# Key transposition for the seventh step of each group moved from the PE to the DVE-and-DRAM route, with the engine programs reordered around it

A Trainium2 kernel in raw Bass, reviewed for correctness before it was run.

## The reference

~~~python
import numpy as np
import jax
import jax.numpy as jnp
def _softmax(x, axis=-1):
    return jax.nn.softmax(x, axis=axis)
def _gelu(x):
    return jax.nn.gelu(x, approximate=True)
def _silu(x):
    return jax.nn.silu(x)
def _sigmoid(x):
    return jax.nn.sigmoid(x)
def _layernorm(x, axis=-1, eps=1e-05):
    m = jnp.mean(x, axis=axis, keepdims=True)
    v = jnp.var(x, axis=axis, keepdims=True)
    return (x - m) / jnp.sqrt(v + eps)
def _scatter_add(tgt, idx, src, axis=0):
    return tgt.at[idx].add(src)
def _segment_sum(src, seg, n):
    return jax.ops.segment_sum(src, seg, n)
kernel_name = 'mk_prb_d1_jaxref_r8_c0c512'
def setup_inputs(seed: int=0):
    np.random.seed(seed)
    _w = jnp.asarray
    def _L0_attn_setup():
        import jax, jax.numpy as jnp
        import numpy as np
        BATCH, SEQ, HIDDEN = (2, 512, 512)
        HEADS, HEAD_DIM, BLOCK = (32, 128, 32)
        LAYER_IDX, N_LAYERS = (1, 32)
        EPS = 1e-05
        def _decays():
            base = 1.0 / 2.0 ** (8.0 / HEADS)
            exponent = jnp.arange(HEADS, dtype=jnp.float32) + 1.0
            factor = 1.0 - LAYER_IDX / (N_LAYERS - 1 + 1e-05) + 1e-05
            slope = (base ** exponent * factor)[:, None, None]
            r = jnp.arange(BLOCK, dtype=jnp.float32) + 1.0
            q_decay = jnp.exp(-slope * r[:, None])
            k_decay = jnp.exp(-slope * (BLOCK - r)[:, None])
            diff = r[:, None] - r[None, :]
            diag = slope[None] * diff[None, None]
            diag = jnp.where(diag >= 0, -diag, -jnp.inf)
            diag_decay = jnp.exp(diag)
            block_decay = jnp.exp(-slope * BLOCK)
            return (q_decay, k_decay, diag_decay, block_decay)
        key = jax.random.key(seed)
        ks = jax.random.split(key, 5)
        s = 0.02
        return {'hidden_states': jax.random.normal(ks[0], (BATCH, SEQ, HIDDEN), jnp.float32), 'qkv_w': jax.random.normal(ks[1], (3 * HEADS * HEAD_DIM, HIDDEN), jnp.float32) * s, 'out_w': jax.random.normal(ks[2], (HIDDEN, HEADS * HEAD_DIM), jnp.float32) * s, 'gate_w': jax.random.normal(ks[3], (HEADS * HEAD_DIM, HIDDEN), jnp.float32) * s, 'norm_w': jnp.ones((HEADS * HEAD_DIM,), jnp.float32)}
    _L0_attn_in = _L0_attn_setup()
    def _L0_ffn_setup():
        import jax, jax.numpy as jnp
        import numpy as np
        R = 16
        NUM_EXPERTS = 8
        TOP_K = 2
        LORA_ALPHA = 32
        SCALING = LORA_ALPHA / R
        key = jax.random.key(seed)
        ks = jax.random.split(key, 6)
        d_in, d_out = (512, 512)
        x = jax.random.normal(ks[0], (4, 256, d_in), dtype=jnp.float32)
        W_base = jax.random.normal(ks[1], (d_out, d_in), dtype=jnp.float32) * 0.02
        b_base = jax.random.normal(ks[2], (d_out,), dtype=jnp.float32) * 0.02
        W_router = jax.random.normal(ks[3], (NUM_EXPERTS, d_in), dtype=jnp.float32) * 0.01
        A = jax.random.normal(ks[4], (NUM_EXPERTS, R, d_in), dtype=jnp.float32) * 0.02
        B = jax.random.normal(ks[5], (NUM_EXPERTS, d_out, R), dtype=jnp.float32) * 0.02
        return {'x': x, 'W_base': W_base, 'b_base': b_base, 'W_router': W_router, 'A': A, 'B': B}
    _L0_ffn_in = _L0_ffn_setup()
    _d = {'L0_attn_hidden_states': _L0_attn_in['hidden_states'], 'L0_attn_qkv_w': _L0_attn_in['qkv_w'], 'L0_attn_out_w': _L0_attn_in['out_w'], 'L0_attn_gate_w': _L0_attn_in['gate_w'], 'L0_attn_norm_w': _L0_attn_in['norm_w'], 'L0_ffn_W_base': _L0_ffn_in['W_base'], 'L0_ffn_b_base': _L0_ffn_in['b_base'], 'L0_ffn_W_router': _L0_ffn_in['W_router'], 'L0_ffn_A': _L0_ffn_in['A'], 'L0_ffn_B': _L0_ffn_in['B']}
    _x0 = _d['L0_attn_hidden_states']
    _d['L0_attn_hidden_states'] = jax.random.normal(jax.random.fold_in(jax.random.key(seed), 1), (2, 512, 512), dtype=_x0.dtype)
    del _x0
    return _d
def reference(L0_attn_hidden_states, L0_attn_qkv_w, L0_attn_out_w, L0_attn_gate_w, L0_attn_norm_w, L0_ffn_W_base, L0_ffn_b_base, L0_ffn_W_router, L0_ffn_A, L0_ffn_B):
    def _L0_attn_ref(hidden_states, qkv_w, out_w, gate_w, norm_w):
        import jax, jax.numpy as jnp
        import numpy as np
        BATCH, SEQ, HIDDEN = (2, 512, 512)
        HEADS, HEAD_DIM, BLOCK = (32, 128, 32)
        LAYER_IDX, N_LAYERS = (1, 32)
        EPS = 1e-05
        def _decays():
            base = 1.0 / 2.0 ** (8.0 / HEADS)
            exponent = jnp.arange(HEADS, dtype=jnp.float32) + 1.0
            factor = 1.0 - LAYER_IDX / (N_LAYERS - 1 + 1e-05) + 1e-05
            slope = (base ** exponent * factor)[:, None, None]
            r = jnp.arange(BLOCK, dtype=jnp.float32) + 1.0
            q_decay = jnp.exp(-slope * r[:, None])
            k_decay = jnp.exp(-slope * (BLOCK - r)[:, None])
            diff = r[:, None] - r[None, :]
            diag = slope[None] * diff[None, None]
            diag = jnp.where(diag >= 0, -diag, -jnp.inf)
            diag_decay = jnp.exp(diag)
            block_decay = jnp.exp(-slope * BLOCK)
            return (q_decay, k_decay, diag_decay, block_decay)
        b, s, _ = hidden_states.shape
        h, d, bs = (HEADS, HEAD_DIM, BLOCK)
        nb = s // bs
        q_decay, k_decay, diag_decay, block_decay = _decays()
        qkv = jax.nn.silu(hidden_states @ qkv_w.T)
        qkv = qkv.reshape(b, s, h, 3, d)
        q = jnp.moveaxis(qkv[:, :, :, 0], 2, 1)
        k = jnp.moveaxis(qkv[:, :, :, 1], 2, 1)
        v = jnp.moveaxis(qkv[:, :, :, 2], 2, 1)
        def to_blocks(x):
            return jnp.moveaxis(x.reshape(b, h, nb, bs, d), 2, 0)
        qb, kb, vb = (to_blocks(q), to_blocks(k), to_blocks(v))
        def step(kv, blk):
            cq, ck, cv = blk
            scores = jnp.einsum('bhnd,bhmd->bhnm', cq, ck) * diag_decay
            intra = jnp.einsum('bhnm,bhmd->bhnd', scores, cv)
            inter = jnp.einsum('bhnd,bhde->bhne', cq * q_decay, kv)
            kv_next = kv * block_decay + jnp.einsum('bhnd,bhne->bhde', ck * k_decay, cv)
            return (kv_next, intra + inter)
        kv0 = jnp.zeros((b, h, d, d), hidden_states.dtype)
        _, out_blocks = jax.lax.scan(step, kv0, (qb, kb, vb))
        attn = jnp.moveaxis(out_blocks, 0, 2)
        attn = attn.reshape(b, h, s, d).transpose(0, 2, 1, 3).reshape(b, s, h * d)
        xf = attn.astype(jnp.float32)
        xf = xf * jax.lax.rsqrt(jnp.mean(xf * xf, axis=-1, keepdims=True) + EPS)
        normed = norm_w * xf.astype(attn.dtype)
        gate = jax.nn.sigmoid(hidden_states @ gate_w.T)
        return gate * normed @ out_w.T
    def _L0_ffn_ref(x, W_base, b_base, W_router, A, B):
        import jax, jax.numpy as jnp
        import numpy as np
        R = 16
        NUM_EXPERTS = 8
        TOP_K = 2
        LORA_ALPHA = 32
        SCALING = LORA_ALPHA / R
        orig_shape = x.shape
        d_in = x.shape[-1]
        x_flat = x.reshape(-1, d_in)
        logits = x_flat @ W_router.T
        probs = jax.nn.softmax(logits, axis=-1)
        topk_probs, topk_idx = jax.lax.top_k(probs, TOP_K)
        topk_probs = topk_probs / jnp.sum(topk_probs, axis=-1, keepdims=True)
        onehot = jax.nn.one_hot(topk_idx, NUM_EXPERTS, dtype=x.dtype)
        combine = jnp.einsum('nk,nke->ne', topk_probs, onehot)
        h = jnp.einsum('nd,erd->ner', x_flat, A)
        hw = h * combine[:, :, None]
        expert_out = jnp.einsum('ner,eor->no', hw, B) * SCALING
        base_out = x_flat @ W_base.T + b_base
        out = base_out + expert_out
        return out.reshape(*orig_shape[:-1], W_base.shape[0])
    x = L0_attn_hidden_states
    xn = _layernorm(x, axis=-1)
    x = x + _L0_attn_ref(xn, L0_attn_qkv_w, L0_attn_out_w, L0_attn_gate_w, L0_attn_norm_w) + _L0_ffn_ref(xn, L0_ffn_W_base, L0_ffn_b_base, L0_ffn_W_router, L0_ffn_A, L0_ffn_B)
    return x
_drawn_inputs = setup_inputs
def setup_inputs(seed=0):
    import zlib
    import numpy as np
    out = dict(_drawn_inputs(seed))
    spreads = {'L0_attn_norm_w': (1.0, 0.2)}
    factors = {'L0_ffn_b_base': 3.786}
    for name, (base, spread) in spreads.items():
        noise = np.random.default_rng([zlib.crc32(name.encode()), seed]).standard_normal(out[name].shape)
        drawn = base * np.exp(spread * noise) if base else spread * noise
        out[name] = jnp.asarray(drawn.astype(out[name].dtype))
    for name, factor in factors.items():
        out[name] = (out[name] * factor).astype(out[name].dtype)
    return out
~~~

## The kernel before

This version passed the check below.

Parts that the change does not touch are left out, as marked.

~~~python
from contextlib import ExitStack
import concourse.bass as bass
from concourse import mybir
F32 = mybir.dt.float32
F32R = mybir.dt.float32r
ALU = mybir.AluOpType
ACT = mybir.ActivationFunctionType
AX = mybir.AxisListType
P = 128
BATCH, SEQ, HID = 2, 512, 512
HEADS, D = 32, 128
KC = HID // P
TB = SEQ // P
NTB = BATCH * TB
GH = 2
GROUPS = HEADS // GH
EXPERTS, RANK, TOP_K = 8, 16, 2
ER = EXPERTS * RANK
LORA_SCALING = 32 / RANK
EPS = 1e-5
CONSTS = 6
SGS = HEADS // 4
STEPS = 8
UNITS = 8
V1, V2, QK1, QK2, G23, QK3, QK0, G01 = range(UNITS)
LAST = -UNITS
NEXT = UNITS
EV = {LAST + QK0: -1, V1: 0, V2: 1, QK1: 2, QK2: 3, QK3: 4, QK0: 5}
HEAD_OF = {LAST + QK0: 0, QK1: 1, QK2: 2, QK3: 3, QK0: 4}
UNIT_OF_HEAD = (LAST + QK0, QK1, QK2, QK3)
PRODUCT = {1: (0, 0), 2: (1, 1), 3: (6, 2), 4: (2, 6), 5: (3, 3), 6: (4, 4), 7: (5, 5)}
PIECE_OF = {1: 1, 2: 3, 3: 4, 4: 3, 5: 2, 6: 2, 7: 2}
BANK_OF = {1: "p", 2: "p", 3: "r", 4: "q", 5: "r", 6: "q", 7: "q"}
ROW = {"p": 0, "r": 0, "q": 1, "x": 1}
COL = {"p": 0, "r": 1, "q": 0, "x": 1}
BANK_AT = {(0, 0): "p", (0, 1): "r", (1, 0): "q", (1, 1): "x"}
HALF = 2 * P
G_AT = (0, 1, 2, 0, 2, 1, 0, 2)
G_FREE = (-4, 0, 0, 4, 4, 8, 8, 12)
MOVED = (0, 1, 3, 4, 5, 7)
TURNED = (2, 6)
SLOPES = tuple(2.0 ** (-8.0 / HEADS * (h + 1)) * (1.0 - 1 / (32 - 1 + 1e-5) + 1e-5) for h in range(HEADS))
def at_least(eng, sem, value):
    if isinstance(value, int) and value <= 0:
        return
    eng.wait_ge(sem, value)
def unit(g, i):
    return UNITS * g + i
def turned_by_pe(g, s):
    return len(TURNED) * g + TURNED.index(s)
def ev(g, i):
    return 6 * g + EV[i]
def raw_full(g, k):
    return 32 * (5 * g + (k // 2 + 2))
def weights_in(g, i):
    return raw_full(g, RAW_OF[i])
RAW_OF = {V1: 0, V2: 1, QK1: 2, QK2: 3, G23: 5, QK3: 6, QK0: 7, G01: 9, NEXT + V1: 10, NEXT + V2: 11}
RAW_WO = (4, 8)
FFN_W = (160, 162, 163, 161)
FFN_B = 164
def build(nc, x, w_chunks, norm_w, a_router, b_base, slopes, out):
    x_tok = x.rearrange("b (t p) c -> p (b t) c", p=P)
    out_tok = out.rearrange("b (t p) c -> p (b t) c", p=P)
    near_dram = nc.dram_tensor("near_dram", (HEADS, P, 2 * P), F32, kind="Internal").ap()
    keys_dram = nc.dram_tensor("keys_dram", (2, P, D // 32, 64), F32, kind="Internal").ap()
    hw_dram = nc.dram_tensor("hw_dram", (P, NTB * P), F32, kind="Internal").ap()
    ctx = ExitStack()
    with ctx:
        def sb(name, shape, dt=F32, at=ctx):
            return at.enter_context(nc.sbuf_tensor(name, shape, dt))
        def bank(name, n=1):
            return ctx.enter_context(nc.psum_tensor(name, [P, n, 512], F32))
        def sem(name):
            return ctx.enter_context(nc.semaphore(name))
        k_fade = sb("k_fade", [P, 2, HEADS])
        rs = sb("rs", [P, 4, NTB])
        b_hi = sb("b_hi", [P, 3, 2, SEQ], F32R)
        b_lo = sb("b_lo", [P, 3, 2, SEQ], F32R)
        with ExitStack() as early:
            near = [sb(f"near{i}", [P, HEADS // 2, 2 * P], at=early) for i in range(2)]
        c_hi = sb("c_hi", [P, 4, 2, SEQ], F32R)
        c_lo = sb("c_lo", [P, 4, 2, SEQ], F32R)
        acc = sb("acc", [P, NTB, HID])
        w_hi = [sb(f"w_hi{i}", [P, 7, 256], F32R) for i in range(2)]
        w_lo = [sb(f"w_lo{i}", [P, 7, 256], F32R) for i in range(2)]
        raw = [sb(f"raw{i}", [P, 4, 256]) for i in range(2)]
        combo = sb("combo", [P, 4, 256])
        xs = sb("xs", [P, SEQ])
        ys = sb("ys", [P, SEQ])
        tanh_g = sb("tanh_g", [P, 4, SEQ])
# ... lines 91 to 93 left out
        fade = sb("fade", [P, HALF])
        keys_t = sb("keys_t", [P, 2, D])
        state_hi = sb("state_hi", [P, D], F32R)
        state_lo = sb("state_lo", [P, D], F32R)
        cross = k_blocks = sb("cross", [P, HALF])
        ident = sb("ident", [P, P])
        q_hi, q_lo, k_hi, k_lo, q_odd, k_all, y = ([None] * BATCH for _ in range(7))
        for b in range(BATCH):
            with ExitStack() as within:
# ... lines 103 to 195 left out
        k_turned, blocks_turned, k_faded, fades_now, state_made, shi_done, slo_done = (
            sem(n) for n in ("k_turned", "blocks_turned", "k_faded", "fades_now", "state_made", "shi_done", "slo_done"))
        keys_out, keys_in = ({s: sem(f"{n}{s}") for s in MOVED} for n in ("keys_out", "keys_in"))
        cross_ready, cross_made, att_whole = sem("cross_ready"), sem("cross_made"), sem("att_whole")
        att_ready, squared, summed, gated_done = sem("att_ready"), sem("squared"), sem("summed"), sem("gated_done")
        ghi_done, glo_done, out_ready, acc_done = sem("ghi_done"), sem("glo_done"), sem("out_ready"), sem("acc_done")
# ... lines 202 to 212 left out
        def even(cols):
            return cols.rearrange("p (a t n) -> p a t n", t=2, n=P)[:, :, 0, :]
        def odd(cols):
            return cols.rearrange("p (a t n) -> p a t n", t=2, n=P)[:, :, 1, :]
        @block.sync
        def _(sp):
            def load_rows(slot, first, second):
                for r, q in enumerate((first, second)):
                    sp.dma_start(raw[slot][:, 2 * r:2 * r + 2, :], w_chunks[bass.ds(q, 1)].rearrange("a p (c n) -> (a p) c n", c=2)).then_inc(raw_in[slot], 16)
            def load_v(slot, half, first, second, step):
                for r, (q, by) in enumerate(((first, step), (second, 3))):
                    sp.dma_start(raw[slot][:, 2 * r:2 * r + 2, :], w_chunks[bass.ds(q, 2, by)][:, :, half * 256:half * 256 + 256].rearrange("a p n -> p a n")).then_inc(raw_in[slot], 16)
            def load_base(slot, first, second):
                for c, q in enumerate((first, second)):
                    sp.dma_start(raw[slot][:, c:4:2, :], w_chunks[bass.ds(q, 1)].rearrange("a p (r n) -> (a p) r n", r=2)).then_inc(raw_in[slot], 16)
            def load_near(head):
                at_least(sp, odd_masked, 2 * head)
                at_least(sp, masked, 2 * head)
                sp.dma_start(table[:], near_dram[bass.ds(head, 1)].rearrange("a p n -> (a p) n")).then_inc(near_in, 16)
            def load_fade(head):
                at_least(sp, cross_made, 2 * head)
                sp.dma_start(fade[:], near_dram[bass.ds(head, 1), 0:1].rearrange("a p n -> (a p) n").to_broadcast([P, HALF])).then_inc(fade_in, 16)
            def move_keys(g, s):
                sp.wait_ge(blocks_turned, STEPS * g + s + 1)
                for i in range(D // 32):
                    sp.dma_start(keys_dram[MOVED.index(s) % 2, :, i, :].rearrange("(j t) n -> t j n", j=4),
                                 k_blocks[32 * i:32 * i + 32, :].rearrange("t (j n) -> t j n", j=4)).then_inc(keys_out[s], 16)
                sp.wait_ge(keys_out[s], 64 * g + 64)
                at_least(sp, state_made, STEPS * g + s)
                for a in range(2):
                    sp.dma_start(keys_t[:, a, :].rearrange("p (i c) -> p i c", c=32), keys_dram[MOVED.index(s) % 2, :, :, 32 * a:32 * a + 32]).then_inc(keys_in[s], 16)
            def load_y(u, b):
                sp.wait_ge(scored if u == 0 else cross_ready, STEPS * SGS - 1 + b)
                if b == 1:
                    sp.wait_ge(blocks_turned, STEPS * SGS)
                for t in (2 * u, 2 * u + 1):
                    sp.dma_start(y[b][:, t, :], x_tok[:, b * TB + t, :]).then_inc(y_in[b][u], 16)
            def unit_taken(g, i):
                sp.wait_ge(wlo[3], unit(g, i) + 1)
            for t in (0, 2):
                sp.dma_start(acc[:, t, :], x_tok[:, t, :]).then_inc(x_in[t], 16)
            load_rows(0, 0, 3)
            for t in range(TB, NTB):
                sp.dma_start(acc[:, t, :], x_tok[:, t, :]).then_inc(x_in[t], 16)
            load_rows(1, 4, 7)
            sp.dma_start(ar[:], a_router).then_inc(ar_in, 16)
            sp.dma_start(slope[:], slopes.rearrange("(a h) -> a h", a=1).to_broadcast([P, HEADS])).then_inc(slope_in, 16)
            sp.dma_start(norm[:], norm_w).then_inc(norm_in, 16)
            sp.wait_ge(first_qlo, 1)
            sp.wait_ge(first_wlo, 1)
            load_v(0, 0, 1, 11, 1)
            for i in range(2):
                if i == 1:
                    sp.wait_ge(first_wlo, 2)
                    load_v(1, 1, 1, 11, 1)
                sp.wait_ge(near_made, HEADS // 2 * (i + 1))
# ... lines 269 to 272 left out
            def body(g, first=False, final=False):
                move_keys(g, 0)
                unit_taken(g, V1)
                load_rows(0, 20 * g + 5, 20 * g + 6)
                unit_taken(g, V2)
                load_rows(1, 20 * g + 10, 20 * g + 12)
                move_keys(g, 1)
                load_near(4 * g + 1)
                unit_taken(g, QK1)
# ... lines 282 to 284 left out
                load_fade(4 * g + 1)
                move_keys(g, 3)
                if first:
                    sp.wait_ge(hwt_done, 2)
# ... lines 289 to 291 left out
                unit_taken(g, G23)
                if final:
                    load_base(1, FFN_W[0], FFN_W[2])
                else:
                    load_rows(1, 20 * g + 20, 20 * g + 22)
                load_near(4 * g + 2)
                move_keys(g, 4)
                if not final:
                    load_fade(4 * g + 2)
                unit_taken(g, QK3)
                if final:
                    sp.wait_ge(hw_out, 16)
                    sp.dma_start(raw[0][:, :, :].rearrange("p a n -> p (a n)"), hw_dram).then_inc(raw_in[0], 16)
                    load_fade(4 * g + 2)
                    sp.wait_ge(hwlo_done, 1)
                    sp.dma_start(raw[0][:, 0:2, :], w_chunks[FFN_B:FFN_B + 1].rearrange("a p (c n) -> (a p) c n", c=2)).then_inc(raw_in[0], 16)
                    sp.wait_ge(btlo_done, 1)
                load_rows(0, 20 * g + 18, 20 * g + 19)
                unit_taken(g, QK0)
                if final:
                    load_base(1, FFN_W[1], FFN_W[3])
                else:
                    load_rows(1, 20 * g + 23, 20 * g + 27)
                move_keys(g, 5)
                load_near(4 * g + 3)
                load_fade(4 * g + 3)
                if final:
                    load_y(0, 0)
                move_keys(g, 7)
                if not final:
                    sp.wait_ge(wolo, 2 * g + 2)
                    load_v(0, 0, 20 * g + 21, 20 * g + 31, 3)
                    unit_taken(g, G01)
                    load_v(1, 1, 20 * g + 21, 20 * g + 31, 3)
                    load_near(4 * g + 4)
                    load_fade(4 * g + 4)
            body(0, first=True)
            with sp.Fori(1, SGS - 1) as g:
                body(g)
            body(SGS - 1, final=True)
            sp.wait_ge(att_ready, STEPS * (SGS - 1) + 4)
            sp.dma_start(base_b[:], b_base.rearrange("(a h) -> a h", a=1).to_broadcast([P, HID])).then_inc(bias_in, 16)
            load_y(0, 1)
            load_y(1, 0)
            load_y(1, 1)
            for t in (0, 1, 2, 3, 4, 5, 6, 7):
                if t < TB:
                    sp.wait_ge(result_done, t + 1)
                    if t >= 2:
                        for c in "pq":
                            sp.wait_ge(free[c], unit(SGS - 1, G01) + 1)
# ... lines 343 to 352 left out
        def _(pool):
# ... lines 354 to 391 left out
            def body(g, first=False, final=False):
# ... lines 393 to 423 left out
                def add_square(s):
                    if first and s < 0:
                        return
                    N = STEPS * g + s
# ... lines 428 to 561 left out
        def _(act):
# ... lines 563 to 567 left out
            def units(g):
# ... lines 569 to 590 left out
                def silu(i, c):
# ... lines 592 to 598 left out
                    elif ROW[c] == 1:
                        at_least(act, scored, before(i, b))
                        s = 2 * (HEAD_OF[i] - 1) + b
                        if s in MOVED:
                            act.wait_ge(blocks_turned, STEPS * g + s + 1)
                        to, of = k_all[b][:], banks[c]
# ... lines 605 to 648 left out
            def body(g, first=False, final=False):
# ... lines 650 to 685 left out
                def probs(s):
                    N = STEPS * g + s
# ... lines 688 to 690 left out
                    copy(p_hi[:], score[:, :, 0:HALF]).then_inc(phi_done, 1)
                def keys(s):
                    N, h = STEPS * g + s, s // 2
                    act.wait_ge(fades_now, g + 1)
                    if s in MOVED:
                        act.wait_ge(keys_in[s], 32 * g + 32)
                        of = keys_t
                    else:
                        act.wait_ge(k_turned, turned_by_pe(g, s) + 1)
                        at_least(act, state_made, N)
                        of = side[:, 0:HALF].rearrange("p (t d) -> p t d", t=2)
                    copy(keys_t[:, 0, :], of[:, 0, :], scale=k_fade_now[:, 0, h:h + 1])
                    copy(keys_t[:, 1, :], of[:, 1, :], scale=k_fade_now[:, 1, h:h + 1]).then_inc(k_faded, 1)
                def state_high(s):
                    N = STEPS * g + s
# ... lines 706 to 708 left out
                def squares(s):
                    if first and s < 0:
                        return
                    N = STEPS * g + s
                    act.wait_ge(att_whole, N + 1)
                    at_least(act, summed, N)
                    act.activation(square[:], att, ACT.Square).then_inc(squared, 1)
                def gated_hi(s):
                    if first and s < 0:
                        return
                    N = STEPS * g + s
# ... lines 720 to 722 left out
                if final:
# ... lines 724 to 728 left out
                    copy_u3(V1)
                    keys(0)
                    silu(V1, "p")
                    hi(V1, "p")
# ... lines 733 to 756 left out
                    whole(V2, "r")
                    keys(1)
                    squares(0)
                    copy_m1(QK1)
# ... lines 761 to 781 left out
                    weight(QK2, 4)
                    keys(2)
                    weight(G23, 1)
                    probs(2)
# ... lines 786 to 802 left out
                    probs(3)
                    keys(3)
                    weight(QK3, 1)
                    copy_m1(G23)
# ... lines 807 to 813 left out
                    whole(QK2, "r")
                    weight(QK3, 4)
                    hi(QK2, "r")
                    squares(3)
                    keys(4)
                    hw_high()
                    copy_u3(G23)
                    gate(G23, "x")
                    gated_hi(3)
                    weight(QK0, 2)
                    weight(QK0, 4)
                    gate(G23, "q")
                    gate(G23, "r")
                    copy_m1(QK3)
                    weight(QK0, 3)
                    bt_high()
                    copy_u2(QK3)
                    silu(QK3, "p")
                    whole(QK3, "p")
                    probs(4)
                    copy_u3(QK3)
                    state_high(4)
                    weight(G01, 1)
                    weight(G01, 2)
                    hi(QK3, "p")
                    probs(5)
                    keys(5)
                    squares(4)
                    state_high(5)
                    silu(QK3, "x")
                    hi(QK3, "x")
                    gated_hi(4)
                    silu(QK3, "q")
                    hi(QK3, "q")
                    silu(QK3, "r")
                    whole(QK3, "r")
                    copy_m1(QK0)
                    hi(QK3, "r")
                    weight(G01, 4)
                    squares(5)
                    weight(G01, 3)
                    probs(6)
                    keys(6)
                    copy_u2(QK0)
                    gated_hi(5)
                    out_weight(1)
                    state_high(6)
                    copy_u3(QK0)
                    squares(6)
                    keys(7)
                    gated_hi(6)
                    probs(7)
                    state_high(7)
                    copy_m1(G01)
                    copy_u2(G01)
                    squares(7)
                    copy_u3(G01)
                    scale_part(0)
                    scale_part(1)
# ... lines 873 to 881 left out
                copy_u3(V1)
                keys(0)
                silu(V1, "p")
                hi(V1, "p")
# ... lines 886 to 909 left out
                whole(V2, "r")
                keys(1)
                squares(0)
                copy_m1(QK1)
# ... lines 914 to 934 left out
                weight(QK2, 4)
                keys(2)
                weight(G23, 1)
                probs(2)
# ... lines 939 to 955 left out
                probs(3)
                keys(3)
                weight(QK3, 1)
                copy_m1(G23)
# ... lines 960 to 964 left out
                silu(QK2, "r")
                copy_u2(G23)
                whole(QK2, "r")
                weight(QK3, 4)
                hi(QK2, "r")
                squares(3)
                keys(4)
                copy_u3(G23)
                gate(G23, "x")
                gated_hi(3)
                weight(QK0, 2)
                weight(QK0, 4)
                gate(G23, "q")
                gate(G23, "r")
                copy_m1(QK3)
                weight(QK0, 3)
                copy_u2(QK3)
                silu(QK3, "p")
                whole(QK3, "p")
                probs(4)
                copy_u3(QK3)
                state_high(4)
                weight(G01, 1)
                weight(G01, 2)
                hi(QK3, "p")
                probs(5)
                keys(5)
                squares(4)
                state_high(5)
                silu(QK3, "x")
                hi(QK3, "x")
                gated_hi(4)
                silu(QK3, "q")
                hi(QK3, "q")
                silu(QK3, "r")
                whole(QK3, "r")
                copy_m1(QK0)
                hi(QK3, "r")
                weight(G01, 4)
                squares(5)
                weight(G01, 3)
                probs(6)
                keys(6)
                copy_u2(QK0)
                gated_hi(5)
                out_weight(1)
                silu(QK0, "p")
                state_high(6)
                whole(QK0, "p")
                copy_u3(QK0)
                hi(QK0, "p")
                squares(6)
                silu(QK0, "q")
                keys(7)
                gated_hi(6)
                hi(QK0, "q")
                probs(7)
                state_high(7)
                silu(QK0, "x")
# ... lines 1024 to 1146 left out
        def _(dve):
            done = [0]
            def link(ins):
                done[0] += 1
                ins.then_inc(ln, 1)
                dve.wait_ge(ln, done[0])
            def refine(k, cols, last=None):
                v, y_, a, b = (rs[:, i, cols] for i in range(4))
                dve.wait_ge(pow_done, k)
                link(dve.tensor_tensor(a, y_, y_, ALU.mult))
                link(dve.scalar_tensor_tensor(out=b, in0=a, scalar=-0.5, in1=v, op0=ALU.mult, op1=ALU.mult))
                root = dve.scalar_tensor_tensor(out=y_, in0=b, scalar=1.5, in1=y_, op0=ALU.add, op1=ALU.mult)
                if last is None:
                    link(root)
                else:
# ... lines 1162 to 1191 left out
            def body(g, first=False, final=False):
                make_u2_, make_c22_, make_c12_, lo_ = units(g)
                def make_u2(i):
                    if not (first and i < 0):
                        make_u2_(i)
                def make_c22(i):
                    if not (first and i < 0):
                        make_c22_(i)
                def make_c12(i):
                    if not (first and i < 0):
                        make_c12_(i)
                def lo(i, c):
                    if not (first and i < 0):
                        lo_(i, c)
                def take_fades():
                    if first:
                        dve.wait_ge(near_made, HEADS + 2)
                    at_least(dve, k_faded, STEPS * g)
                    dve.tensor_copy(k_fade_now[:], k_fade[:, :, bass.ds(4 * g, 4)]).then_inc(fades_now, 1)
                def turn_keys(s):
                    b = s % 2
                    if first and s < 2:
                        dve.wait_ge(first_silu, {0: 2, 1: 4}[b])
                    else:
                        u = UNIT_OF_HEAD[s // 2]
                        dve.wait_ge(silued["qx"[b]], ev(g, u) + 1)
                    last = MOVED[MOVED.index(s) - 1]
                    if s:
                        dve.wait_ge(keys_out[last], 64 * g + 64)
                    else:
                        at_least(dve, keys_out[last], 64 * g)
                    dve.transpose(k_blocks[:, :].rearrange("p (j a c) -> p j a c", a=2, c=32),
                                  k_all[b][:, 0:HALF].rearrange("p (a j c) -> p j a c", a=2, c=32)).then_inc(blocks_turned, 2 if s - 1 in TURNED else 1)
                def mask(s):
                    N = STEPS * g + s
                    dve.wait_ge(scored, N + 1)
                    dve.wait_ge(near_in, 16 * (4 * g + s // 2) + 16)
                    at_least(dve, att_ready, N)
                    dve.tensor_tensor(p_odd[:], score[:, :, HALF:HALF + P], table[:, 0:P].unsqueeze(1).to_broadcast([P, 2, P]),
                                      ALU.mult).then_inc(odd_masked, 1)
                    dve.tensor_tensor(score[:, :, 0:HALF], score[:, :, 0:HALF], table[:].unsqueeze(1).to_broadcast([P, 2, HALF]),
                                      ALU.mult).then_inc(masked, 1)
                def probs_lo(s):
                    dve.wait_ge(phi_done, STEPS * g + s + 1)
                    dve.tensor_tensor(p_lo[:], score[:, :, 0:HALF], p_hi[:].bitcast(F32), ALU.subtract).then_inc(plo_done, 1)
                    if first and s == 0:
                        two_best()
                def state_low(s):
                    dve.wait_ge(shi_done, STEPS * g + s + 1)
                    dve.tensor_tensor(state_lo[:], side[:, HALF:HALF + D], state_hi[:].bitcast(F32), ALU.subtract).then_inc(slo_done, 1)
                def fade_cross(s):
                    N = STEPS * g + s
                    dve.wait_ge(cross_ready, N + 1)
                    dve.wait_ge(fade_in, 16 * (4 * g + s // 2) + 16)
                    dve.wait_ge(keys_out[(1, 1, 3, 4, 5, 5, 7, 7)[s]], 64 * g + 64)
                    dve.tensor_tensor(cross[:], side[:, 0:HALF], fade[:], ALU.mult).then_inc(cross_made, 1)
                def add_cross(s):
                    N = STEPS * g + s
                    dve.wait_ge(att_ready, N + 1)
                    dve.wait_ge(cross_made, N + 1)
                    dve.tensor_tensor(att[:, HALF:], att[:, HALF:], cross[:], ALU.add).then_inc(att_whole, 1)
                def gate_att(s):
                    if first and s < 0:
                        return
                    dve.wait_ge(squared, STEPS * g + s + 1)
                    if s == 0:
                        dve.tensor_copy(norm_now[:], half_norm[:, bass.ds(4 * g, 4)])
                    u = {0: LAST + G01, 1: G23}[s // 4] if s >= 0 else LAST + G23
                    slot = s % 4
                    if first and s == 0:
                        dve.wait_ge(first_gate, TB)
                    at_least(dve, free[BANK_AT[slot // 2, slot % 2]], unit(g, u) + 1)
                    dve.scalar_tensor_tensor(out=att, in0=tanh_g[:, slot, :], scalar=1.0, in1=att, op0=ALU.add, op1=ALU.mult).then_inc(gated_done, 1)
                def gated_lo(s):
                    if first and s < 0:
                        return
                    dve.wait_ge(ghi_done, STEPS * g + s + 1)
                    dve.scalar_tensor_tensor(out=g_lo[G_AT[s]][:], in0=att, scalar=norm_now[:, s // 2 % 4:s // 2 % 4 + 1],
                                             in1=g_hi[G_AT[s]][:].bitcast(F32), op0=ALU.mult, op1=ALU.subtract).then_inc(glo_done, 1)
                def experts(a):
# ... lines 1272 to 1362 left out
                if final:
                    turn_keys(0)
                    take_fades()
                    make_c12(LAST + G01)
# ... lines 1367 to 1375 left out
                    lo(V1, "r")
                    turn_keys(1)
                    make_u2(V2)
                    add_out(-3)
# ... lines 1380 to 1406 left out
                    probs_lo(2)
                    turn_keys(3)
                    add_out(-1)
                    gated_lo(1)
# ... lines 1411 to 1418 left out
                    lo(QK2, "q")
                    turn_keys(4)
                    lo(QK2, "x")
                    probs_lo(3)
                    make_c12(QK2)
                    state_low(3)
                    add_out(0)
                    make_u2(G23)
                    add_out(1)
                    lo(QK2, "r")
                    fade_cross(3)
                    add_cross(3)
                    gate_att(3)
                    add_out(2)
                    make_c22(G23)
                    add_out(3)
                    gated_lo(3)
                    turn_keys(5)
                    make_c12(G23)
                    add_out(4)
                    make_u2(QK3)
                    mask(4)
                    add_out(5)
                    probs_lo(4)
                    state_low(4)
                    make_c22(QK3)
                    mask(5)
                    lo(QK3, "p")
                    fade_cross(4)
                    add_cross(4)
                    probs_lo(5)
                    gate_att(4)
                    make_c12(QK3)
                    state_low(5)
                    gated_lo(4)
                    lo(QK3, "x")
                    lo(QK3, "q")
                    add_out(6)
                    fade_cross(5)
                    lo(QK3, "r")
                    add_cross(5)
                    gate_att(5)
                    mask(6)
                    make_u2(QK0)
                    probs_lo(6)
                    turn_keys(7)
                    gated_lo(5)
                    add_out(7)
                    state_low(6)
                    make_c22(QK0)
                    fade_cross(6)
                    add_cross(6)
                    gate_att(6)
                    add_base(QK0, "p")
                    mask(7)
                    gated_lo(6)
# ... lines 1475 to 1509 left out
                    return
                turn_keys(0)
                take_fades()
                make_c12(LAST + G01)
# ... lines 1514 to 1522 left out
                lo(V1, "r")
                turn_keys(1)
                make_u2(V2)
                add_out(-3)
# ... lines 1527 to 1553 left out
                probs_lo(2)
                turn_keys(3)
                add_out(-1)
                gated_lo(1)
# ... lines 1558 to 1565 left out
                lo(QK2, "q")
                turn_keys(4)
                lo(QK2, "x")
                probs_lo(3)
                make_c12(QK2)
                state_low(3)
                add_out(0)
                make_u2(G23)
                add_out(1)
                lo(QK2, "r")
                fade_cross(3)
                add_cross(3)
                gate_att(3)
                add_out(2)
                make_c22(G23)
                add_out(3)
                gated_lo(3)
                turn_keys(5)
                make_c12(G23)
                add_out(4)
                make_u2(QK3)
                mask(4)
                add_out(5)
                probs_lo(4)
                state_low(4)
                make_c22(QK3)
                mask(5)
                lo(QK3, "p")
                fade_cross(4)
                add_cross(4)
                probs_lo(5)
                gate_att(4)
                make_c12(QK3)
                state_low(5)
                gated_lo(4)
                lo(QK3, "x")
                lo(QK3, "q")
                add_out(6)
                fade_cross(5)
                lo(QK3, "r")
                add_cross(5)
                gate_att(5)
                mask(6)
                make_u2(QK0)
                probs_lo(6)
                turn_keys(7)
                gated_lo(5)
                add_out(7)
                state_low(6)
                make_c22(QK0)
                lo(QK0, "p")
                fade_cross(6)
                add_cross(6)
                gate_att(6)
                mask(7)
                gated_lo(6)
# ... lines 1622 to 1645 left out
            def variance(n):
# ... lines 1647 to 1651 left out
                ts = slice(part[n][0], part[n][-1] + 1)
                dve.tensor_scalar(rs[:, 0, ts], mean_var[:, ts, 1], EPS, None, ALU.add).then_inc(pow_ready, 1)
                dve.wait_ge(pow_ready, n + 1)
            def normalise(n):
# ... lines 1656 to 1691 left out
            dve.wait_ge(norm_in, 16)
            link(dve.tensor_scalar(half_norm[:], norm[:], 0.5, None, ALU.mult))
            normalise(2)
            tokens_lo(4)
# ... lines 1696 to 1718 left out
        def _(pe):
# ... lines 1720 to 1755 left out
            def body(g, first=False, final=False):
# ... lines 1757 to 1764 left out
                def scores(s, with_state=False):
                    N = STEPS * g + s
# ... lines 1767 to 1775 left out
                    if with_state:
                        state(s)
                    if s in TURNED:
                        at_least(pe, cross_made, N)
                        for t in range(2):
# ... lines 1781 to 1788 left out
                def state(s):
# ... lines 1790 to 1795 left out
                    for t in range(2):
                        mm = pe.matmul(side[:, HALF:HALF + D], keys_t[:, t, :], v_01[r, b][:, t, head_cols(s)], start=t == 0, stop=t == 1,
                                       skip_group_check=True)
                    mm.then_inc(state_made, 1)
# ... lines 1800 to 1803 left out
                def attend(s):
                    N = STEPS * g + s
# ... lines 1806 to 1876 left out
                if final:
# ... lines 1878 to 1906 left out
                    scores(3)
                    prod(QK2, 3)
                    prod(G23, 1)
                    state(3)
                    prod(G23, 6)
                    output(0)
                    prod(G23, 2)
                    output(1)
                    inter(3)
                    attend(3)
                    prod(G23, 7)
                    output(2)
                    prod(G23, 5)
                    output(3)
                    prod(G23, 3, 4)
                    prod(QK3, 1)
                    output(4)
                    prod(QK3, 6, 2)
                    scores(4, with_state=True)
                    output(5)
                    prod(QK3, 7)
                    prod(QK3, 5)
                    scores(5)
                    inter(4)
                    attend(4)
                    prod(QK3, 3, 4)
                    state(5)
                    prod(QK0, 1)
                    output(6)
                    inter(5)
                    attend(5)
                    scores(6)
                    prod(QK0, 6)
                    output(7)
                    prod(QK0, 2)
                    state(6)
                    prod(QK0, 5, 7)
                    inter(6)
                    attend(6)
                    prod(QK0, 4)
                    scores(7)
                    prod(QK0, 3)
                    state(7)
                    prod(G01, 1)
                    output(8)
                    inter(7)
                    prod(G01, 6)
                    more_experts(0)
                    rms(0, 0)
                    output(9)
                    attend(7)
# ... lines 1958 to 1999 left out
                scores(3)
                prod(QK2, 3)
                prod(G23, 1)
                state(3)
                prod(G23, 6)
                output(0)
                prod(G23, 2)
                output(1)
                inter(3)
                attend(3)
                prod(G23, 7)
                output(2)
                prod(G23, 5)
                output(3)
                prod(G23, 3, 4)
                prod(QK3, 1)
                output(4)
                prod(QK3, 6, 2)
                scores(4, with_state=True)
                output(5)
                prod(QK3, 7)
                prod(QK3, 5)
                scores(5)
                inter(4)
                attend(4)
                prod(QK3, 3, 4)
                state(5)
                prod(QK0, 1)
                output(6)
                inter(5)
                attend(5)
                scores(6)
                prod(QK0, 6)
                output(7)
                prod(QK0, 2)
                state(6)
                prod(QK0, 5, 7)
                inter(6)
                attend(6)
                prod(QK0, 4)
                scores(7)
                prod(QK0, 3)
                state(7)
                prod(G01, 1)
                output(8)
                inter(7)
                prod(G01, 6)
                output(9)
                attend(7)
                output(10)
                prod(G01, 5, 7)
# ... lines 2051 to 2136 left out
def kernel(L0_attn_hidden_states, L0_attn_qkv_w, L0_attn_out_w, L0_attn_gate_w, L0_attn_norm_w,
# ... lines 2138 to 2167 left out
    args = [nc.dram_tensor(n, a.shape, mb.dt.from_np(a.dtype), kind="ExternalInput").ap() for n, a in arrays.items()]
    args.append(nc.dram_tensor("out", (BATCH, SEQ, HID), F32, kind="ExternalOutput").ap())
# ... lines 2170 to 2173 left out
~~~

## The change

The keys of step 6 now take the route of the other moved steps: a DVE block transpose into `k_blocks`, four DMAs to `keys_dram`, then two DMAs back into `keys_t`. This frees the PE and the `side` bank from one pair of transposes per group. A third DRAM place keeps consecutive moved steps in different places. ACT and PE finish the "x" and "q" banks of QK3 earlier, so the DVE can turn step 6 right after `add_cross(4)`.

~~~diff
--- before.py
+++ after.py
@@ -36,10 +36,11 @@
 BANK_AT = {(0, 0): "p", (0, 1): "r", (1, 0): "q", (1, 1): "x"}
 HALF = 2 * P
 G_AT = (0, 1, 2, 0, 2, 1, 0, 2)
 G_FREE = (-4, 0, 0, 4, 4, 8, 8, 12)
-MOVED = (0, 1, 3, 4, 5, 7)
-TURNED = (2, 6)
+MOVED = (0, 1, 3, 4, 5, 6, 7)
+TURNED = (2,)
+PLACE = (0, 1, None, 0, 1, 0, 1, 2)
 SLOPES = tuple(2.0 ** (-8.0 / HEADS * (h + 1)) * (1.0 - 1 / (32 - 1 + 1e-5) + 1e-5) for h in range(HEADS))
 def at_least(eng, sem, value):
     if isinstance(value, int) and value <= 0:
         return
@@ -61,9 +62,9 @@
 def build(nc, x, w_chunks, norm_w, a_router, b_base, slopes, out):
     x_tok = x.rearrange("b (t p) c -> p (b t) c", p=P)
     out_tok = out.rearrange("b (t p) c -> p (b t) c", p=P)
     near_dram = nc.dram_tensor("near_dram", (HEADS, P, 2 * P), F32, kind="Internal").ap()
-    keys_dram = nc.dram_tensor("keys_dram", (2, P, D // 32, 64), F32, kind="Internal").ap()
+    keys_dram = nc.dram_tensor("keys_dram", (3, P, D // 32, 64), F32, kind="Internal").ap()
     hw_dram = nc.dram_tensor("hw_dram", (P, NTB * P), F32, kind="Internal").ap()
     ctx = ExitStack()
     with ctx:
         def sb(name, shape, dt=F32, at=ctx):
@@ -234,14 +235,14 @@
                 sp.dma_start(fade[:], near_dram[bass.ds(head, 1), 0:1].rearrange("a p n -> (a p) n").to_broadcast([P, HALF])).then_inc(fade_in, 16)
             def move_keys(g, s):
                 sp.wait_ge(blocks_turned, STEPS * g + s + 1)
                 for i in range(D // 32):
-                    sp.dma_start(keys_dram[MOVED.index(s) % 2, :, i, :].rearrange("(j t) n -> t j n", j=4),
+                    sp.dma_start(keys_dram[PLACE[s], :, i, :].rearrange("(j t) n -> t j n", j=4),
                                  k_blocks[32 * i:32 * i + 32, :].rearrange("t (j n) -> t j n", j=4)).then_inc(keys_out[s], 16)
                 sp.wait_ge(keys_out[s], 64 * g + 64)
                 at_least(sp, state_made, STEPS * g + s)
                 for a in range(2):
-                    sp.dma_start(keys_t[:, a, :].rearrange("p (i c) -> p i c", c=32), keys_dram[MOVED.index(s) % 2, :, :, 32 * a:32 * a + 32]).then_inc(keys_in[s], 16)
+                    sp.dma_start(keys_t[:, a, :].rearrange("p (i c) -> p i c", c=32), keys_dram[PLACE[s], :, :, 32 * a:32 * a + 32]).then_inc(keys_in[s], 16)
             def load_y(u, b):
                 sp.wait_ge(scored if u == 0 else cross_ready, STEPS * SGS - 1 + b)
                 if b == 1:
                     sp.wait_ge(blocks_turned, STEPS * SGS)
@@ -313,8 +314,9 @@
                 else:
                     load_rows(1, 20 * g + 23, 20 * g + 27)
                 move_keys(g, 5)
                 load_near(4 * g + 3)
+                move_keys(g, 6)
                 load_fade(4 * g + 3)
                 if final:
                     load_y(0, 0)
                 move_keys(g, 7)
@@ -835,17 +837,17 @@
                     state_high(4)
                     weight(G01, 1)
                     weight(G01, 2)
                     hi(QK3, "p")
+                    silu(QK3, "x")
+                    hi(QK3, "x")
+                    keys(5)
                     probs(5)
-                    keys(5)
+                    silu(QK3, "q")
                     squares(4)
                     state_high(5)
-                    silu(QK3, "x")
-                    hi(QK3, "x")
+                    hi(QK3, "q")
                     gated_hi(4)
-                    silu(QK3, "q")
-                    hi(QK3, "q")
                     silu(QK3, "r")
                     whole(QK3, "r")
                     copy_m1(QK0)
                     hi(QK3, "r")
@@ -986,17 +988,17 @@
                 state_high(4)
                 weight(G01, 1)
                 weight(G01, 2)
                 hi(QK3, "p")
+                silu(QK3, "x")
+                hi(QK3, "x")
+                keys(5)
                 probs(5)
-                keys(5)
+                silu(QK3, "q")
                 squares(4)
                 state_high(5)
-                silu(QK3, "x")
-                hi(QK3, "x")
+                hi(QK3, "q")
                 gated_hi(4)
-                silu(QK3, "q")
-                hi(QK3, "q")
                 silu(QK3, "r")
                 whole(QK3, "r")
                 copy_m1(QK0)
                 hi(QK3, "r")
@@ -1214,8 +1216,10 @@
                         dve.wait_ge(first_silu, {0: 2, 1: 4}[b])
                     else:
                         u = UNIT_OF_HEAD[s // 2]
                         dve.wait_ge(silued["qx"[b]], ev(g, u) + 1)
+                    if s in (2, 6):
+                        dve.wait_ge(att_whole, STEPS * g + s - 1)
                     last = MOVED[MOVED.index(s) - 1]
                     if s:
                         dve.wait_ge(keys_out[last], 64 * g + 64)
                     else:
@@ -1242,9 +1246,9 @@
                 def fade_cross(s):
                     N = STEPS * g + s
                     dve.wait_ge(cross_ready, N + 1)
                     dve.wait_ge(fade_in, 16 * (4 * g + s // 2) + 16)
-                    dve.wait_ge(keys_out[(1, 1, 3, 4, 5, 5, 7, 7)[s]], 64 * g + 64)
+                    dve.wait_ge(keys_out[(1, 1, 3, 4, 5, 6, 7, 7)[s]], 64 * g + 64)
                     dve.tensor_tensor(cross[:], side[:, 0:HALF], fade[:], ALU.mult).then_inc(cross_made, 1)
                 def add_cross(s):
                     N = STEPS * g + s
                     dve.wait_ge(att_ready, N + 1)
@@ -1445,8 +1449,9 @@
                     mask(5)
                     lo(QK3, "p")
                     fade_cross(4)
                     add_cross(4)
+                    turn_keys(6)
                     probs_lo(5)
                     gate_att(4)
                     make_c12(QK3)
                     state_low(5)
@@ -1592,8 +1597,9 @@
                 mask(5)
                 lo(QK3, "p")
                 fade_cross(4)
                 add_cross(4)
+                turn_keys(6)
                 probs_lo(5)
                 gate_att(4)
                 make_c12(QK3)
                 state_low(5)
@@ -1928,9 +1934,9 @@
                     prod(QK3, 5)
                     scores(5)
                     inter(4)
                     attend(4)
-                    prod(QK3, 3, 4)
+                    prod(QK3, 4, 3)
                     state(5)
                     prod(QK0, 1)
                     output(6)
                     inter(5)
@@ -2021,9 +2027,9 @@
                 prod(QK3, 5)
                 scores(5)
                 inter(4)
                 attend(4)
-                prod(QK3, 3, 4)
+                prod(QK3, 4, 3)
                 state(5)
                 prod(QK0, 1)
                 output(6)
                 inter(5)
~~~

## The check

The check is the build for the chip, then a run in the instruction-level simulator with its race detector on. The run must end, and the outputs must be finite and agree with the reference within bounds. The ways it can end:

A. it passes
B. a data race: two accesses to the same memory (SBUF, PSUM or DRAM) that nothing orders, a PSUM bank conflict among them
C. a semaphore race: a wait that different increments can meet, or an increment or clear that is not ordered with a wait and can change what the wait sees
D. deadlock or hang: instructions wait on each other for ever, whether the build finds the cycle, the simulator stops, or the run times out
E. NaN or inf turns up in an output or on the way
F. wrong values: finite, but they differ from the reference by more than the check allows
G. a read of memory that was never written or still holds another tile's data, or an access out of bounds
H. the build refuses the kernel: no space, an operand or instruction that the hardware rules do not allow, or a check of the builder such as low-precision accumulation
I. the chip stops the program with an error

## The review, before the run

**Counts.** `turn_keys` adds `2 if s - 1 in TURNED else 1` to `blocks_turned`. With `TURNED = (2,)`, steps 0, 1, 3, 4, 5, 6, 7 leave 8g + 1, 2, 4, 5, 6, 7, 8. Every wait of the form `STEPS * g + s + 1` is met by its own step, and the total is 8 per group, or 64 at the end, as `load_y` expects. `k_turned` now rises once per group, and `turned_by_pe(g, 2) + 1` is g + 1. The new `keys_out[6]` gains 64 and `keys_in[6]` gains 32 per group, matching their waits.

**`k_blocks`, the same memory as `cross`.**
- `turn_keys(6)` writes it just after `add_cross(4)` reads it. The new `dve.wait_ge(att_whole, STEPS * g + s - 1)` waits for 8g + 5, which is exactly the count after `add_cross(4)`.
- The DMAs of step 5 are covered by `keys_out[last]`, with `last` = 5.
- `fade_cross(5)` then overwrites it and now waits for `keys_out[6]`.
- `turn_keys(7)` waits for `keys_out[6]`. It follows `gate_att(5)`, whose `squared` wait orders it after `add_cross(5)`.

**`keys_dram`.** Steps 0, 3, 5 use place 0; steps 1, 4, 6 use place 1; step 7 uses place 2.
- Step 6 overwrites step 4. `move_keys(g, 5)` has already waited for `state_made` of 8g + 5, so `state(4)` is done, and `keys_in[4]` completed before it.
- Step 0 of the next group overwrites step 5. `move_keys(g, 6)` waited for 8g + 6.
- Step 1 of the next group overwrites step 6. `move_keys(g, 7)` waited for 8g + 7.

**`keys_t`.** The reload for step 6 waits for `state_made` of 8g + 6, so `state(5)` has read the old keys.

**`k_all[0]`.** `turn_keys(6)` waits for `silued["q"]` at `ev(g, QK3) + 1`. The next writer, `silu(QK0, "q")`, computes s = 6, which is now in `MOVED`, so it waits for `blocks_turned` of 8g + 7. In the last group `load_y(0, 0)` may reuse this space. SP has already passed `move_keys(g, 6)`, which waits for 63, and it also waits for `scored` of 63.

**Deadlock, the DVE stop at `turn_keys(6)`.** It needs `silu(QK3, "q")`. Ahead of that, ACT needs four things:
- `silu(QK3, "x")` needs `make_c22(QK3)`, `scores(5)` and `turn_keys(5)`, all issued earlier.
- `keys(5)` needs SP and `state(4)`.
- `probs(5)` needs `mask(5)`, earlier on DVE.
- Product 4 is issued after `attend(4)`.

None of these needs DVE work beyond `turn_keys(6)`. `squares(4)` and `state_high(5)` moved behind `silu(QK3, "q")`, and nothing leading to that silu needs them.

**Deadlock, SP.** `load_near(4g + 3)` needs `mask(5)`, which precedes `turn_keys(6)`. `move_keys(6)` stands before `load_fade(4g + 3)`, as it must: that load waits for `fade_cross(5)`, which waits for `keys_out[6]`. `move_keys(6)` also waits for `state(5)`, which needs only `keys(5)` and earlier work. The G01 rows are loaded before `move_keys(5)`.

**PE order.** `prod(QK3, 4, 3)` puts bank q before bank r. QK0 already runs 4 then 3 while G23 runs 3 then 4, so the product code accepts both orders. Within each bank the accumulation order is unchanged.

**PSUM `side`.** `scores(6)` loses its transposes and their `cross_made` wait. `state(6)` still follows `fade_cross(5)`: `keys(6)` comes after `squares(5)` on ACT, and that waits for `att_whole` of step 5. Steps 3, 5 and 7 already ran without a transpose.

**Numerics and build.** Step 6 uses the layout, batch and fade index form of steps 0 and 4. Relative silu and hi order over p, x, q, r is unchanged. The change takes two more semaphores out of the 256 on the core, of which some are reserved.

**Least trusted place.** `silu(QK3, "x")` and `hi(QK3, "x")` now run before `probs(5)`, which used to imply `scores(5)` was done. Protection of `k_hi[1]` now rests on `at_least(act, scored, before(i, b))`, and the body of `before` is not shown. Its other uses suggest 8g + 6 here.

Chances: A 84%, B 6%, C 1%, D 5%, E 0.5%, F 1.5%, G 0.5%, H 1%, I 0.5%.

Forecast: A

## The result

The version passed the check. It also gave the right result on a Trainium2 chip.

## An earlier try

An earlier version of this change failed with a data race:

~~~text
RaceCondition: Single-core race (core 0)
WRITE(cross) without proper synchronization with prior op READ(cross) which is DVE instruction #176, but this WRITE is only synchronized with DVE instructions through #175.
Prior Instruction I-3474 : DVE TensorTensor wait:S[cross_made]>=5 out=[dt.float32@att_set+256:[[512, 128], [1, 256]]] in=[dt.float32@att_set+256:[[512, 128], [1, 256]], dt.float32@cross_set:[[256, 128], [1, 256]]] op=AluOpType.add  update:S[att_whole]++1
Current Instruction I-3477 : DVE StreamTranspose wait:S[keys_out5]>=64 out=[dt.float32@cross_set:[[256, 128], [1, 256]]] in=[dt.float32@k_all0_set:[[512, 128], [32, 4], [128, 2], [1, 32]]]  update:S[blocks_turned]++1
~~~

From that version to this one:

~~~diff
--- before.py
+++ after.py
@@ -1211,18 +1211,20 @@
                     at_least(dve, k_faded, STEPS * g)
                     dve.tensor_copy(k_fade_now[:], k_fade[:, :, bass.ds(4 * g, 4)]).then_inc(fades_now, 1)
                 def turn_keys(s):
                     b = s % 2
                     if first and s < 2:
                         dve.wait_ge(first_silu, {0: 2, 1: 4}[b])
                     else:
                         u = UNIT_OF_HEAD[s // 2]
                         dve.wait_ge(silued["qx"[b]], ev(g, u) + 1)
+                    if s in (2, 6):
+                        dve.wait_ge(att_whole, STEPS * g + s - 1)
                     last = MOVED[MOVED.index(s) - 1]
                     if s:
                         dve.wait_ge(keys_out[last], 64 * g + 64)
                     else:
                         at_least(dve, keys_out[last], 64 * g)
                     dve.transpose(k_blocks[:, :].rearrange("p (j a c) -> p j a c", a=2, c=32),
                                   k_all[b][:, 0:HALF].rearrange("p (a j c) -> p j a c", a=2, c=32)).then_inc(blocks_turned, 2 if s - 1 in TURNED else 1)
                 def mask(s):
                     N = STEPS * g + s
~~~

## Which parts matter

Each of these was run through the same check:

- the change without its part at lines 238 to 243 (from `sp.dma_start(keys_dram[MOVED.index(s) % 2, :, i, :].rearrange("(j t) n`) of the kernel before: passed the check
- the change without its part at lines 990 to 1218 (from `probs(5)`) of the kernel before: deadlocked ("DeadlockException: Deadlock detected! / simulate(): machine quiescent with 12 timeline(s) still parked — deadlock: /   core 0 I-163: parked on SemWait { wait: SyncWait { sync_type: semaphore, id: 201, ant_name: Some("blocks_turned"), wait_mode: sem_ge_imm, wait_value: Some(7), wait_reg: None }, receive_overhead_ns: 0 }")
- the change without its part at lines 1246 to 1449 (from `dve.wait_ge(keys_out[(1, 1, 3, 4, 5, 5, 7, 7)[s]], 64 * g + 64)`) of the kernel before: failed with a data race ("RaceCondition: Single-core race (core 0) / WRITE(cross) without proper synchronization with prior op READ(cross) that updates keys_out6 to 16, but this WRITE only waited on keys_out6 >= 0. The prior op is SDMA packets on HWDGE queue of SP (qSPDynamicHW) engines 0,1,2,3,4,5,6,7,8,9,10,11,12,13,14,15 (#73 on engine 0). / Prior Instruction I-163 :  SP DMACopy wait:S[blocks_turned]>=7 out=[dt.float32@keys_dram_set+32768:[[256, 32], [8192, 4], [1, 64]]] in=[dt.float32@cross_set:[[256, 32], [64, 4], [1, 64]]] queue=qSPDynamicHW mode=Copy oob_is_err=True cce_op")

## Why

The change adds one more user of a buffer that is already reused heavily. `cross = k_blocks = sb("cross", [P, HALF])` is one SBUF tensor. Around step 6 it is read by `add_cross(4)`, written by `turn_keys(6)`, read by four DMAs, then written by `fade_cross(5)`.

**Read by `add_cross(4)`, then write by `turn_keys(6)`.** Both run on the DVE, one directly after the other. The new line `dve.wait_ge(att_whole, STEPS * g + s - 1)` waits for 8g + 5, which `add_cross(4)` supplies. The earlier try lacked only this line and the `if` above it, and failed with a race. Its prior operation waits `cross_made>=5`, which is step 4 of group 0. Its current operation waits `keys_out5>=64`, which is `turn_keys(6)` of group 0. Program order on one engine was not accepted as an ordering.

**Read by the DMAs of step 6, then write by `fade_cross(5)`.** The wait table entry for step 5 changed from 5 to 6, so `fade_cross(5)` waits for `keys_out[6]` at 64g + 64. That is four DMAs of 16. The run that restored the old table, and also dropped `turn_keys(6)` from the final body, raced. The prior operation waits `blocks_turned>=7`, writes `keys_dram_set+32768` (place 1) and raises `keys_out6`, so it is the first step 6 DMA of group 0. The message is cut before the writer. By code order that is `fade_cross(5)`, since `turn_keys(7)` does wait for `keys_out[6]`. The message concerns group 0, so the final body's missing `turn_keys(6)` is not what it reports.

**ACT order.** On the DVE, `turn_keys(6)` stands before `gate_att(4)`, and it waits for `silu(QK3, "q")`. In the old ACT order `gated_hi(4)` stands before that silu. The new order puts silu "q" first. The run without the reorder of the non-final body, and without the `att_whole` wait, deadlocked. The one printed timeline, I-163, was parked on `blocks_turned` at 7. The race message of the other run shows I-163 as an SP DMACopy with that same wait, so this is taken to be `move_keys(0, 6)`. Every wait shown is for a count to reach a value and the counts only rise, so removing one cannot create a deadlock, and the ACT order is the cause. The likely cycle is that the DVE waits at `turn_keys(6)` for the silu, while ACT waits at `gated_hi(4)` for `gate_att(4)`, which is queued behind `turn_keys(6)`. The wait inside `gated_hi` is left out above, and only one of the 12 parked timelines is printed, so that last link is inferred.

**Counts.** With `TURNED = (2,)`, only `turn_keys(3)` adds 2 to `blocks_turned`. The total stays 8 per group and step 6 reaches 8g + 7. Leaving 6 in `TURNED` while it is also in `MOVED` would make `turn_keys(7)` add 2 and shift every later group (not run).

**`keys_t`.** The DMAs of step 6 into it wait for `state_made` of 8g + 6, so `state(5)` has read the old keys.

**`keys_dram` places.** The run that kept `MOVED.index(s) % 2` passed. There, step 7 and step 0 of the next group share place 0. The third place is therefore not needed to pass this check, although the stated intent gives it that role. Which shown or hidden wait orders that pair is not settled.

The swap to `prod(QK3, 4, 3)` and the reorder in the final ACT body were not run alone.

## On a chip

The result reports that this version also gave the right result on a Trainium2 chip, which shows no wrong value in what was run but does not cover other timings. The Trainium skill's page on VectorE perf modes states that, with no semaphore, back-to-back DVE operations can read stale data after a write. The race here was a write after a read, a case for which that page gives no measurement.

## The review in hindsight

The forecast was right. The deciding steps were the two orderings on `k_blocks`: the review worked `att_whole` out to 8g + 5, "exactly the count after `add_cross(4)`", and noted that `fade_cross(5)` "now waits for `keys_out[6]`". The earlier try and one run with a part left out failed with races on `cross` at these places.

One gap is real but small. The deadlock section lists what ACT needs before `silu(QK3, "q")` and names `squares(4)` and `state_high(5)` as moved behind it. It never mentions `gated_hi(4)`, which moved behind it too. The run with the old order in the non-final body deadlocked, and `gated_hi(4)` is the likely link, because `gate_att(4)` follows `turn_keys(6)` on the DVE. The conclusion held because the new order removes that dependency.

The place called least trusted, `at_least(act, scored, before(i, b))`, raised no failure in the full run.

## What to carry to other kernels

When a new write goes into a buffer with two names, list every reader and writer of the memory in order and, for each pair of which at least one writes, find the semaphore wait, chain of waits or explicit drain that orders it, including pairs on one engine (apart from two PE matmuls or transposes on one row tile, which complete in order). The earlier try raced between adjacent DVE instructions, and a wait left on the previous step's DMA raced too. When an instruction with a new wait is inserted or moved forward on one engine, check that the engine which signals it does not first wait, directly or through another engine, for work queued behind that instruction.
